# A change to a kernel

A Trainium2 kernel in raw Bass. Each change is traced through the code before it is run; then its result is given, and at the end why.

## The inputs

From the reference program:

~~~python
kernel_name = 'mk_flamingo_gated_d2_seqx_r8_f9cc7d'
~~~

The reference program's inputs, by name, type and shape:

~~~text
x: float32 [16, 64, 128]
ctx_1024: float32 [16, 64, 128]
fside_1xSxS2_0: float32 [1, 64, 64]
mask_BxS2_bk0: bool [16, 64]
g_xattn: float32 [2]
g_ffn: float32 [2]
L0_xattn_Wq: float32 [128, 128]
L0_xattn_bq: float32 [128]
L0_xattn_Wk: float32 [128, 128]
L0_xattn_bk: float32 [128]
L0_xattn_Wv: float32 [128, 128]
L0_xattn_bv: float32 [128]
L0_xattn_Wo: float32 [128, 128]
L0_xattn_bo: float32 [128]
L0_ffn_gate_w: float32 [8, 128]
L0_ffn_shared_gate: float32 [256, 128]
L0_ffn_shared_up: float32 [256, 128]
L0_ffn_shared_down: float32 [128, 256]
L0_ffn_r_gate: float32 [8, 256, 128]
L0_ffn_r_up: float32 [8, 256, 128]
L0_ffn_r_down: float32 [8, 128, 256]
L1_xattn_in_proj_w: float32 [384, 128]
L1_xattn_in_proj_b: float32 [384]
L1_xattn_out_proj_w: float32 [128, 128]
L1_xattn_out_proj_b: float32 [128]
L1_ffn_wi_w: float32 [512, 128]
L1_ffn_wo_w: float32 [128, 512]
L1_ffn_lora_As: float32 [8, 16, 128]
L1_ffn_lora_Bs: float32 [8, 512, 16]
L1_ffn_top_k_indices: int32 [2]
L1_ffn_top_k_values: float32 [2]
~~~

## The kernel

This version passes the check below. Parts that the changes do not touch are left out, as marked.

~~~python
from contextlib import ExitStack
import concourse.bass as bass
from concourse import mybir
F32 = mybir.dt.float32
BF16 = mybir.dt.bfloat16
U32 = mybir.dt.uint32
I32 = mybir.dt.int32
ALU = mybir.AluOpType
ACT = mybir.ActivationFunctionType
AX = mybir.AxisListType
B, S, D = 16, 64, 128
H, DK = 16, 8
T = B * S
P = 128
TILES = T // P
CH = 2
TPC = TILES // CH
TC = T // CH
PIECES = 4
TPP = TILES // PIECES
PAIRS = B // 2
# ... lines 22 to 24 left out
E, F = 8, 256
SLOT_TILES = TILES + E - 1
ROW_TILES = E * TILES + SLOT_TILES - TILES
GROUPS = [(0, 4), (4, 6), (6, 8)]
# ... lines 29 to 34 left out
NEG = -3.4028234663852886e38
WK, WV, BK, BV, BQ = 0, D, 2 * D, 2 * D + 1, 2 * D + 2
WQ, WO, WGATE = 2 * D + 3, 3 * D + 3, 4 * D + 3
ATT_COLS = 4 * D + 3 + E
ID, ONESX, W8, THR, TRI8, JT = 0, 128, 192, 200, 208, 272
HM = JT + 16
REG, JP = HM + H // 2, HM + H // 2 + E
# ... lines 42 to 46 left out
def mid_bcast(ap, n):
    dims = [list(d) for d in ap.ap]
    return bass.AP(ap.tensor, ap.offset, dims[:1] + [[0, n]] + dims[1:])
def build(nc, x_in, ctx_in, att0, att1, consts, constb, rows, shared, rgu, rdn, ffn1, lora, topi,
          bias, mask, tok_ids, empty_in, out):
    with ExitStack() as ctx:
        def sb(name, shape, dt=F32):
            return ctx.enter_context(nc.sbuf_tensor(name, shape, dt))
        def sem(name):
            return ctx.enter_context(nc.semaphore(name))
        bank = [ctx.enter_context(nc.psum_tensor(f"bank{i}", [P, 512], F32)) for i in range(8)]
        xs_dram = nc.dram_tensor("sorted_rows", [ROW_TILES * P, ROW], F32).ap()
        y_dram = nc.dram_tensor("routed_rows", [T, D], F32).ap()
# ... lines 60 to 66 stand in the diff
        wdn = sb("wdn", [P, E * 2 * D])
        wf1 = sb("wf1", [P, 2 * F1])
        tki = sb("tki", [1, TOPK], I32)
        msk = sb("msk", [P, PAIRS, S], mybir.dt.uint8)
        bia = sb("bia", [P, S])
        empty = sb("empty", [P, ROW])
        bm = wsh[:, 0:PAIRS * S].rearrange("p (a k) -> p a k", a=PAIRS)
        tg = sb("tg", [P, 4])
        zb = sb("zb", [P, 32], BF16)
        xr = [sb(f"xr{i}", [P, TILES, D]) for i in range(2)]
        xres = [xr[0], xr[1], xr[0], xr[1], xr[0]]
        xb = sb("xb", [P, TILES, D])
        xn = sb("xn", [P, TILES, D])
        xnT = sb("xnT", [P, T])
        st = sb("st", [P, TILES, 6])
        mv = sb("mv", [P, TILES, 2])
        ve = sb("ve", [P, TILES])
        nhalf = sb("nhalf", [P, TILES])
        rstd = sb("rstd", [P, TILES])
# ... lines 86 to 100 left out
        hsT = big[:, 0:2 * T].rearrange("p (f t) -> p f t", f=2)
        XS = big[:, 2 * T:2 * T + SLOT_TILES * ROW].rearrange("p (j c) -> p j c", c=ROW)
        o = 2 * T + SLOT_TILES * ROW
        ys = big[:, o:o + SLOT_TILES * D].rearrange("p (j c) -> p j c", c=D)
        yg = big[:, o + SLOT_TILES * D:o + SLOT_TILES * D + T].rearrange("p (i c) -> p i c", c=D)
        h1T = big[:, 0:FB1 * T].rearrange("p (f t) -> p f t", f=FB1)
        r0 = big[:, FB1 * T:FB1 * T + 2 * TC].rearrange("p (a t) -> p a t", a=2)
        r1 = big[:, FB1 * T + 2 * TC:FB1 * T + 4 * TC].rearrange("p (a t) -> p a t", a=2)
        weff = wgu[:, 0:TOPK * F1].rearrange("p (k f) -> p k f", k=TOPK)
        eq = sb("eq", [P, TILES, E])
        wv = sb("wv", [P, TILES, E])
# ... lines 112 to 117 stand in the diff
        nt = sb("nt", [P, E])
# ... lines 119 to 127 stand in the diff
        teo = sb("teo", [1, SLOT_TILES], I32)
        tbj = sb("tbj", [1, SLOT_TILES, E])
        tbf = sb("tbf", [1, SLOT_TILES])
        row0f = sb("row0f", [1, SLOT_TILES])
        row0 = sb("row0", [1, SLOT_TILES], I32)
        xs = Pe[:, :, :].rearrange("p a b -> p (a b)")[:, 0:TILES * ROW].rearrange("p (i c) -> p i c", c=ROW)
        tnh, gac = Sa, Sx
        xsT = sb("xsT", [P, 2, P])
        o = o + SLOT_TILES * D + T
        hr = big[:, o:o + 2 * F].rearrange("p (a f) -> p a f", a=2)
# ... lines 138 to 144 stand in the diff
            sem, ("d_sh", "d_rgu", "d_rdn", "d_f1", "d_bm", "d_top", "d_lora"))
        d_empty, d_tok, d_init, d_kx, d_scat, d_yscat, d_out = map(
            sem, ("d_empty", "d_tok", "d_init", "d_kx", "d_scat", "d_yscat", "d_out"))
        d_yg = [sem(f"d_yg{a}") for a in range(PIECES)]
        d_xs = [sem(f"d_xs{i}") for i in range(SLOT_TILES)]
        s_zq, s_zv, s_nh, s_kx0, s_kx1, s_kxa = map(sem, ("s_zq", "s_zv", "s_nh", "s_kx0", "s_kx1", "s_kxa"))
        v_chain, a_chain, g_chain = sem("v_chain"), sem("a_chain"), sem("g_chain")
        s_tg, s_bvb, s_ob, s_bo, s_xb = map(sem, ("s_tg", "s_bvb", "s_ob", "s_bo", "s_xb"))
        s_kp, s_kt, s_vp, s_ve, s_qp, s_qt = map(sem, ("s_kp", "s_kt", "s_vp", "s_ve", "s_qp", "s_qt"))
        s_ve_, s_pow, s_nmr, s_xnv, s_xna, s_xT, s_xnT = map(
            sem, ("s_var", "s_pow", "s_nmr", "s_xnv", "s_xna", "s_xT", "s_xnT"))
# ... lines 156 to 162 stand in the diff
        s_t1, s_xsT, s_gu, s_rt, s_rh, s_t2, s_hT, s_y, s_ys = map(
            sem, ("s_t1", "s_xsT", "s_gu", "s_rt", "s_rh", "s_t2", "s_hT", "s_y", "s_ys"))
        s_wl, s_we, s_z, s_r1, s_h1, s_dn, s_fin = map(
            sem, ("s_wl", "s_we", "s_z", "s_r1", "s_h1", "s_dn", "s_fin"))
        XT_BANK = [(2, 3, 4, 5), (7,) * 4, (2, 3, 6, 7), (7,) * 4]
        K_BANK, V_BANK = [(0, 1), (5, 6)], [(6, 7), (0, 1)]
# ... lines 169 to 176 stand in the diff
        RES_X2, RES_L1 = PIECES, 2 * PIECES
        block = ctx.enter_context(nc.Block())
        def tiles(c):
            return slice(c * TPC, (c + 1) * TPC)
        def cols(c, n=TC):
            return slice(c * n, (c + 1) * n)
        def piece(a):
# ... lines 184 to 189 stand in the diff
        def _(sp):
            for c in range(CH):
                sp.dma_start(ctxT[:, cols(c)], ctx_in[:, cols(c)]).then_inc(d_ctx[c], 16)
                sp.dma_start(xr[0][:, tiles(c), :], x_in.rearrange("(i p) d -> p i d", p=P)[:, tiles(c), :])\
                    .then_inc(d_x[c], 16)
            sp.dma_start(row[:, :], bass.AP(rows.tensor, rows.offset, [[0, P], [1, ROW_COLS]])).then_inc(d_row, 16)
            sp.dma_start(tki[:, :], topi).then_inc(d_top, 16)
            sp.dma_start(empty[:, :], empty_in).then_inc(d_empty, 16)
            sp.dma_start(wsh[:, :], shared).then_inc(d_sh, 16)
            sp.dma_start(wgu[:, :], rgu).then_inc(d_rgu, 16)
            sp.dma_start(wdn[:, :], rdn).then_inc(d_rdn, 16)
            sp.wait_ge(d_empty, 16)
            e = empty[:, :]
            sp.dma_start(xs_dram.rearrange("(k p) c -> p k c", p=P),
                         bass.AP(e.tensor, e.offset, [list(e.ap[0]), [0, ROW_TILES], [1, ROW]])).then_inc(d_init, 16)
            sp.dma_start(wat[1][:, :], att1).then_inc(d_att1, 16)
            for r in range(2):
                sp.dma_start(bia[S * r:S * r + S, :], bias).then_inc(d_bm, 16)
                m = mask[r:r + 1, :]
                sp.dma_start(msk[S * r:S * r + S, :, :],
                             bass.AP(m.tensor, m.offset, [[0, S], [2 * S, PAIRS], [1, S]])).then_inc(d_bm, 16)
            sp.dma_start(wf1[:, :], ffn1).then_inc(d_f1, 16)
            sp.wait_ge(s_T, UNITS)
            sp.dma_start(xs[:, :, D:ROW].bitcast(U32), tok_ids.rearrange("p (i c) -> p i c", c=4)).then_inc(d_tok, 16)
            sp.wait_ge(d_top, 16)
            sp.wait_ge(s_S, UNITS)
            for k in range(TOPK):
                i = sp.value_load(tki[0:1, k:k + 1], min_val=0, max_val=E - 1)
# ... lines 218 to 230 stand in the diff
            for h in range(H):
                r = slice(h * DK, (h + 1) * DK)
                sp.dma_start(Kx[r, h % HH, :], KT[r, :]).then_inc(d_kx, 16)
            sp.wait_ge(d_yscat, 16 * SLOT_TILES)
            for a in range(PIECES):
                sp.dma_start(yg[:, piece(a), :], y_dram.rearrange("(i p) d -> p i d", p=P)[:, piece(a), :])\
                    .then_inc(d_yg[a], 16)
            for a in range(PIECES):
                sp.wait_ge(s_fin, a + 1)
                sp.dma_start(out.rearrange("(i p) d -> p i d", p=P)[:, piece(a), :], xres[4][:, piece(a), :])\
                    .then_inc(d_out, 16)
            sp.wait_ge(d_out, 16 * PIECES)
        @block.gpsimd
        def _(pool):
            links = [0]
            def link(ins):
                links[0] += 1
                ins.then_inc(g_chain, 1)
                pool.wait_ge(g_chain, links[0])
# ... lines 250 to 252 left out
            def rstd_of(q, a):
                pool.wait_ge(s_ve_, stat_count(q, a))
                w = piece(a)
                pool.tensor_tensor(rstd[:, w], ve[:, w], nhalf[:, w], ALU.pow).then_inc(s_pow, 1)
            def residual_base(layer, c):
# ... lines 258 to 262 left out
                pool.tensor_tensor(xb[:, tiles(c), :], xres[2 * layer][:, tiles(c), :],
                                   mid_bcast(bo[:, :], TPC), ALU.add).then_inc(s_xb, 1)
# ... lines 265 to 268 left out
            for n, w in enumerate((cols(1, TPP * P), cols(1))):
                pool.wait_ge(s_kt, n + 1)
                for h in range(HH):
                    if h == (2, 0)[n]:
                        rstd_of(0, 2 + n)
                    if n == 1 and h == HH // 2:
                        pool.memset(Vx[:, HH:B, :, :], 0.0).then_inc(s_zv, 1)
                    m = cst[:, HM + h:HM + h + 1]
                    pool.tensor_tensor(Kx[:, h, w], KT[:, w],
                                       bass.AP(m.tensor, m.offset, [list(m.ap[0]), [0, w.stop - w.start]]), ALU.mult)\
# ... lines 279 to 286 stand in the diff
            w = slice(*GROUPS[0])
            pool.wait_ge(s_score, 1)
            pool.tensor_tensor(xs[:, w, 0:D], xn[:, w, :], last_bcast(score[:, w], D), ALU.mult).then_inc(s_xs0, 1)
            pool.wait_ge(d_init, 16)
            pool.wait_ge(d_tok, 16)
            pool.wait_ge(s_xs0, 1)
            pool.wait_ge(s_slot, 1)
# ... lines 294 to 297 left out
            for g in range(1, len(GROUPS)):
                pool.wait_ge(s_slot, g + 1)
# ... lines 300 to 302 left out
            for j in range(SLOT_TILES):
                pool.wait_ge(s_ys, j + 1)
                pool.indirect_dma_start(out=y_dram,
                                        out_offset=bass.IndirectOffsetOnAxis(ap=XS.bitcast(U32)[:, j, D:D + 1], axis=0),
                                        in_=ys[:, j, :], in_offset=None,
                                        bounds_check=T - 1, oob_is_err=False).then_inc(d_yscat, 16)
            for a in range(PIECES):
                rstd_of(2, a)
            for u in range(UNITS + 5):
                if u < UNITS:
# ... lines 313 to 315 left out
                    pool.tensor_tensor(Sx[:, u % 2, :].rearrange("p (h k) -> p h k", h=HH),
                                       Sa[:, u % 2, :].rearrange("p (h k) -> p h k", h=HH),
                                       last_bcast(mx[:, u % 4, :], S), ALU.subtract).then_inc(s_sub, 1)
# ... lines 319 to 323 left out
        def _(act):
            act.dma_start(wat[0][:, :], att0).then_inc(d_att0, 16)
            act.dma_start(cst[:, :], consts).then_inc(d_cst, 16)
            act.dma_start(cstb[:, :].bitcast(mybir.dt.uint16), constb).then_inc(d_cst, 16)
            act.wait_ge(s_zb, 1)
            act.activation(tg[:, :], zb[:, 0:4], ACT.Tanh)
            def k_evac(layer, c):
                act.wait_ge(s_kp, CH * layer + c + 1)
                if layer == 1 and c == 0:
                    act.wait_ge(s_kx0, HH - ACT_HEADS)
                    act.wait_ge(s_kx1, 2 * HH)
# ... lines 335 to 341 stand in the diff
                ins.then_inc(s_xna, 1)
            def xnT_evac(q, a):
                act.wait_ge(s_xT, PIECES * q + a + 1)
                act.activation(xnT[:, cols(a, TPP * P)], bank[XT_BANK[q][a]][:, 0:TPP * P], ACT.Copy).then_inc(s_xnT, 1)
            def shared_tanh(n):
                act.wait_ge(s_shp, n + 1)
                if n >= 2:
                    act.wait_ge(s_shh, n - 1)
# ... lines 350 to 370 left out
            def attention(layer):
                for u in range(UNITS + 1):
# ... lines 373 to 378 left out
                    if u >= 1:
                        w = u - 1
                        act.wait_ge(s_T, U)
                        act.activation(PT[:, 4 * (w % 2):4 * (w % 2) + 4, cols(w // 2, P)],
                                       bank3(2 + w % 2, 4), ACT.Copy).then_inc(s_pt, 1)
                    q = 2 * layer + 1
                    if u == 1 - layer:
                        normalise(2 * layer, 3)
                    if u == 0 and layer == 0:
                        xnT_evac(0, 2)
                    if u == 2:
# ... lines 390 to 401 stand in the diff
                        normalise(q, 1)
                if layer == 0:
                    score_tanh(0)
                    normalise(q, 2)
                    xnT_evac(q, 2)
# ... lines 407 to 432 left out
            for h in range(HH - ACT_HEADS, HH):
                act.activation(Kx[:, h, w], KT[:, w], ACT.Copy, scale=cst[:, HM + h:HM + h + 1]).then_inc(s_kxa, 1)
# ... lines 435 to 437 left out
            act.activation(tg[:, :], row[:, GATES:GATES + 4], ACT.Tanh).then_inc(s_tg, 1)
            normalise(0, 2)
            attention(0)
            for j in range(SLOT_TILES + 2):
                if j < SLOT_TILES:
# ... lines 443 to 445 left out
                    act.activation(xsT[:, j % 2, :], bank[j % 2][:, 0:P], ACT.Copy).then_inc(s_xsT, 1)
                if 1 <= j <= SLOT_TILES:
                    w = j - 1
                    act.wait_ge(s_gu, w + 1)
                    act.wait_ge(s_shh, 4)
                    if w >= 2:
                        act.wait_ge(s_rh, w - 1)
                    act.activation(tnh[:, w % 2, 0:F], bank[2 + w % 2][:, 0:F], ACT.Tanh, scale=0.5).then_inc(s_rt, 1)
                if j >= 2:
# ... lines 455 to 458 left out
                    act.activation(hrT[:, w % 2, :], bank[4 + w % 2][:, 0:F], ACT.Copy).then_inc(s_hT, 1)
# ... lines 460 to 468 left out
        def _(dve):
            links = [0]
            def link(ins):
                links[0] += 1
                ins.then_inc(v_chain, 1)
                dve.wait_ge(v_chain, links[0])
            def stats(q, a):
# ... lines 476 to 483 left out
                dve.tensor_scalar(ve[:, w], mv[:, w, 1], EPS, None, ALU.add).then_inc(s_ve_, 1)
            def mean_rstd(q, a):
                dve.wait_ge(s_pow, stat_count(q, a))
                w = piece(a)
                dve.scalar_tensor_tensor(out=nmr[:, w], in0=mv[:, w, 0], scalar=-1.0,
                                         in1=rstd[:, w], op0=ALU.mult, op1=ALU.mult).then_inc(s_nmr, 1)
            def normalise(q, a):
                mean_rstd(q, a)
                i = a * TPP
                dve.tensor_scalar(xn[:, i, :], xres[q][:, i, :], mv[:, i, 0:1], rstd[:, i:i + 1],
                                  ALU.subtract, ALU.mult).then_inc(s_xnv, 1)
            def bias_cols(layer):
                dve.tensor_scalar(bvb[:, :], ident, 0.0, wat[layer][:, BV:BV + 1], ALU.mult, ALU.add).then_inc(s_bvb, 1)
            def bias_out(layer):
# ... lines 498 to 500 left out
                dve.tensor_scalar(bo[:, :], bo[:, :], tg[:, layer:layer + 1], None, ALU.mult).then_inc(s_bo, 1)
            def v_evac(c):
                dve.wait_ge(s_vp, CH + c + 1)
# ... lines 504 to 510 left out
            def q_evac(layer, a):
                dve.wait_ge(s_qp, PIECES * layer + a + 1)
                for hh in range(2):
                    w = slice(hh * P // 2, (hh + 1) * P // 2)
                    dve.tensor_scalar(QT[w, hh, cols(a, TPP * P)], bank[Q_BANK[layer][a]][w, 0:TPP * P],
                                      wat[layer][w, BQ:BQ + 1], SCALE, ALU.add, ALU.mult).then_inc(s_qt, 1)
            def unit(layer, u):
# ... lines 518 to 520 left out
                if layer == 0:
# ... lines 522 to 524 left out
                    dve.tensor_tensor(Sx[:, u % 2, :].rearrange("p (h k) -> p h k", h=HH), ps,
                                      last_bcast(mx[:, u % 4, :], S), ALU.subtract).then_inc(s_sub, 1)
                else:
# ... lines 528 to 530 left out
                    dve.tensor_tensor(sa, ps, mid_bcast(bm[:, u // 2, :], HH), ALU.add).then_inc(s_add, 1)
                    dve.wait_ge(s_add, u + 1)
                    dve.tensor_reduce(mx[:, u % 4, :], sa, AX.X, ALU.max).then_inc(s_mx, 1)
            def norm(layer, bp):
                dve.wait_ge(s_av, PAIRS * layer + bp + 1)
# ... lines 536 to 538 left out
            def add_out(layer, a):
                dve.wait_ge(s_op, PAIRS * layer + TPP * (a + 1))
                dve.wait_ge(s_xb, CH * layer + a // 2 + 1)
                dve.scalar_tensor_tensor(out=xres[2 * layer + 1][:, piece(a), :],
                                         in0=bank[6][:, 0:TPP * D].rearrange("p (i d) -> p i d", i=TPP),
                                         scalar=tg[:, layer:layer + 1], in1=xb[:, piece(a), :],
                                         op0=ALU.mult, op1=ALU.add).then_inc(s_res, 1)
# ... lines 546 to 549 left out
            def pick(g):
                t0, t1 = GROUPS[g]
                w, n = slice(t0, t1), t1 - t0
                lg = bank[LG_BANK[g]][:, 0:n * E].rearrange("p (i e) -> p i e", e=E)
                dve.wait_ge(s_lg, g + 1)
                dve.tensor_reduce(lmax[:, w], lg, AX.X, ALU.max).then_inc(s_lmax, 1)
                dve.wait_ge(s_lmax, g + 1)
                link(dve.tensor_tensor(eq[:, w, :], lg, last_bcast(lmax[:, w], E), ALU.is_equal))
                link(dve.tensor_tensor(wv[:, w, :], eq[:, w, :], mid_bcast(cst[:, W8:W8 + E], n), ALU.mult))
                link(dve.tensor_reduce(fmx[:, w], wv[:, w, :], AX.X, ALU.max))
# ... lines 560 to 567 stand in the diff
                t0, t1 = GROUPS[g]
# ... lines 569 to 578 stand in the diff
                link(dve.tensor_reduce(nt[0:1, :], cmp8[0:1, :, :], AX.X, ALU.add))
                link(dve.tensor_tensor(nt8[0:1, :, :], mid_bcast(nt[0:1, :], E),
                                       cst[0:1, TRI8:TRI8 + 64].rearrange("p (a b) -> p a b", a=E), ALU.mult))
                link(dve.tensor_reduce(endt[0:1, :], nt8[0:1, :, :], AX.X, ALU.add))
                link(dve.tensor_tensor(tej[:, :, :], mid_bcast(endt[0:1, :], SLOT_TILES),
                                       last_bcast(cst[0:1, JT:JT + SLOT_TILES], E), ALU.is_le))
                link(dve.tensor_reduce(tef[:, :], tej[:, :, :], AX.X, ALU.add))
                link(dve.tensor_tensor(tbj[:, :, :], tej[:, :, :], mid_bcast(nt[0:1, :], SLOT_TILES), ALU.mult))
                link(dve.tensor_reduce(tbf[:, :], tbj[:, :, :], AX.X, ALU.add))
# ... lines 588 to 590 left out
                dve.scalar_tensor_tensor(out=row0[:, :], in0=tef[:, :], scalar=float(T),
                                         in1=row0f[:, :], op0=ALU.mult, op1=ALU.add).then_inc(s_te, 1)
            def attention(layer, step):
                q = 2 * layer + 1
                for bp in range(PAIRS):
                    unit(layer, 2 * bp)
                    if bp == 0 and layer == 0:
                        stats(0, 3)
                    if bp == 0 and layer == 1:
# ... lines 600 to 606 stand in the diff
                        q_evac(layer, 1)
                        if layer == 0:
                            normalise(0, 3)
                            dve.wait_ge(s_tg, 1)
                            dve.wait_ge(d_row, 16)
                            bias_out(0)
                    if bp >= 2:
                        norm(layer, bp - 2)
                    if bp in (4, 6):
                        residual(layer, (bp - 4) // 2)
                if layer == 0:
                    residual(0, 2)
# ... lines 619 to 632 stand in the diff
                        step(n)
                else:
                    norm(1, 6)
                    residual(1, 2)
                    norm(1, 7)
# ... lines 638 to 642 left out
            def shared_step(n):
                c, f = n // 2, n % 2
                g, up = SH_BANKS[n]
# ... lines 646 to 648 left out
                dve.scalar_tensor_tensor(out=hsT[:, f, cols(c)], in0=gac[:, n % 2, :], scalar=0.5,
                                         in1=bank[up][:, :], op0=ALU.mult, op1=ALU.mult).then_inc(s_shh, 1)
            def ffn1_step(s):
# ... lines 652 to 656 left out
                dve.scalar_tensor_tensor(out=h1T[:, f, cols(c)], in0=r1[:, s % 2, :], scalar=row[:, TOPV + 1:TOPV + 2],
                                         in1=r0[:, s % 2, :], op0=ALU.mult, op1=ALU.add).then_inc(s_h1, 1)
# ... lines 659 to 667 left out
            for h in range(HH - ACT_HEADS):
                dve.tensor_scalar(Kx[:, h, w], KT[:, w], cst[:, HM + h:HM + h + 1], None, ALU.mult).then_inc(s_kx0, 1)
            dve.wait_ge(s_zq, 1)
            dve.wait_ge(d_att0, 16)
            bias_cols(0)
            q_evac(0, 0)
            dve.wait_ge(d_x[1], 16)
# ... lines 675 to 685 stand in the diff
                    dve.wait_ge(s_rt, j + 1)
                    link(dve.scalar_tensor_tensor(out=gac[:, j % 2, 0:F], in0=tnh[:, j % 2, 0:F], scalar=1.0,
                                                  in1=g[:, 0:F], op0=ALU.add, op1=ALU.mult))
                    if j >= 2:
# ... lines 690 to 703 stand in the diff
            for k in range(TOPK):
                dve.wait_ge(s_wl, k + 1)
                if k == 0:
                    dve.wait_ge(d_f1, 16)
                dve.tensor_tensor(weff[:, k, :], bank[4 + k][:, :], wf1[:, 0:F1], ALU.add).then_inc(s_we, 1)
            for a in range(PIECES):
                dve.wait_ge(d_yg[a], 16)
                dve.scalar_tensor_tensor(out=xres[2][:, piece(a), :], in0=yg[:, piece(a), :], scalar=tg[:, 2:3],
                                         in1=xb[:, piece(a), :], op0=ALU.mult, op1=ALU.add).then_inc(s_res, 1)
# ... lines 713 to 721 left out
            for a in range(PIECES):
                dve.wait_ge(s_dn, a + 1)
                dve.scalar_tensor_tensor(out=xres[4][:, piece(a), :],
                                         in0=bank[DN_BANK[a]][:, 0:TPP * D].rearrange("p (i d) -> p i d", i=TPP),
                                         scalar=tg[:, 3:4], in1=xres[3][:, piece(a), :],
                                         op0=ALU.mult, op1=ALU.add).then_inc(s_fin, 1)
        @block.tensor
        def _(pe):
            def mm(o, l, r, first=True, last=True, **k):
                return pe.matmul(o, l, r, start=first, stop=last, **k)
            def keep_warm(b, n):
                for _ in range(n):
                    mm(bank[b][0:32, :].rearrange("p (a c) -> p a c", c=32), zb[:, :], mid_bcast(zb[:, :], TC // 32))
            def k_proj(layer, chunks=range(CH)):
                for c in chunks:
                    if layer == 0:
                        pe.wait_ge(d_ctx[c], 16)
                    elif c == 0:
                        pe.wait_ge(d_att1, 16)
                        pe.wait_ge(s_slot, 2)
                    else:
                        pe.wait_ge(s_res, PIECES)
                    mm(bank[K_BANK[layer][c]][:, :], wat[layer][:, WK:WK + D], ctxT[:, cols(c)]).then_inc(s_kp, 1)
# ... lines 745 to 752 left out
            def out_bias(layer):
                if layer == 1:
                    pe.wait_ge(s_ys, SLOT_TILES)
                pe.wait_ge(s_bvb, layer + 1)
                mm(bank[OB_BANK[layer]][:, 0:D], bvb[:, :], wat[layer][:, WO:WO + D]).then_inc(s_ob, 1)
            def xn_transpose(q, a):
                n = PIECES * q + a + 1
# ... lines 760 to 770 stand in the diff
            def q_proj(layer, a):
                pe.wait_ge(s_xnT, PIECES * 2 * layer + a + 1)
                mm(bank[Q_BANK[layer][a]][:, 0:TPP * P], wat[layer][:, WQ:WQ + D], xnT[:, cols(a, TPP * P)])\
                    .then_inc(s_qp, 1)
            def scores(layer, u):
# ... lines 776 to 787 left out
            def transposes(layer, u):
                U = UNITS * layer + u
                if u == 1:
                    pe.wait_ge(s_qt, 2 * (PIECES * layer + 2))
# ... lines 792 to 797 left out
            def values(layer, bp):
                pe.wait_ge(s_pt, UNITS * layer + 2 * bp + 2)
                pe.wait_ge(s_ve, CH * layer + bp // (PAIRS // CH) + 1)
                if layer == 0 and bp < 2:
                    pe.wait_ge(s_qt, 2 * (3 + bp))
                if bp >= 2:
                    pe.wait_ge(s_oT, PAIRS * layer + bp - 1)
# ... lines 805 to 818 left out
            def out_proj(layer, bp):
                pe.wait_ge(s_oT, PAIRS * layer + bp + 1)
                if layer == 1 and bp == 0:
                    pe.wait_ge(s_qt, 2 * (PIECES + 3))
                if bp % TPP == 0 and bp:
                    pe.wait_ge(s_res, (0, RES_L1)[layer] + bp // TPP)
                k = bp % TPP
                mm(bank[6][:, k * D:(k + 1) * D], oT[:, bp * P:(bp + 1) * P], wat[layer][:, WO:WO + D]).then_inc(s_op, 1)
            def attention(layer, step):
                q = 2 * layer + 1
                if layer == 1:
                    pe.wait_ge(d_kx, 16 * H)
                    pe.wait_ge(s_ve, 2 * CH)
                for bp in range(PAIRS + 1):
# ... lines 833 to 837 left out
                    if bp % TPP == 0 and bp < PAIRS:
                        pe.wait_ge(s_qt, 2 * (PIECES * layer + bp // TPP + 1))
                    if layer == 0:
                        if bp == 0:
                            pe.wait_ge(s_kx0, HH - ACT_HEADS)
                            pe.wait_ge(s_kxa, ACT_HEADS)
                            pe.wait_ge(s_kt, CH)
# ... lines 845 to 848 left out
                    for hh in range(2):
# ... lines 850 to 859 left out
                        if bp == PAIRS and hh == 1:
                            pe.wait_ge(s_xnT, PIECES * q + 1)
# ... lines 862 to 871 left out
                    if bp >= 2:
                        values(layer, bp - 2)
                    if bp >= 3:
                        out_proj(layer, bp - 3)
                    if bp == 7:
                        xn_transpose(q, 0)
                if layer == 0:
# ... lines 879 to 894 stand in the diff
                    k_proj(1, (1,))
# ... lines 896 to 901 stand in the diff
                    out_proj(1, 6)
                    step(0)
                    step(1)
                    out_proj(1, 7)
                    xn_transpose(q, 2)
            pe.wait_ge(s_zb, 1)
            keep_warm(2, 9)
# ... lines 909 to 914 left out
            def shared_up(n, halves=(0, 1)):
# ... lines 916 to 920 left out
                if n == 1:
                    pe.wait_ge(s_pt, UNITS)
                    pe.wait_ge(s_oT, PAIRS - 1)
                if n == 2:
                    pe.wait_ge(s_shh, 1)
                if n == 3:
                    pe.wait_ge(s_kt, 2 * CH)
                pe.wait_ge(s_xnT, PIECES + 2 * c + 2)
# ... lines 929 to 932 left out
            def ffn1_up(s):
                c, f = s // FB1, s % FB1
                pe.wait_ge(s_xnT, PIECES * 3 + 2 * c + 2)
# ... lines 936 to 940 left out
                if s == 2:
                    pe.wait_ge(s_oT, 2 * PAIRS)
                if s >= 3:
                    pe.wait_ge(s_h1, s - 2)
                for k in range(TOPK):
                    ins = mm(bank[2 * (s % 3) + k][:, :], weff[:, k, f * P:(f + 1) * P], xnT[:, cols(c)])
                ins.then_inc(s_z, 1)
            def logits(g):
                t0, t1 = GROUPS[g]
                if g == 0:
                    pe.wait_ge(s_sub, UNITS)
                if g == 1:
# ... lines 953 to 1007 stand in the diff
                if j >= 3:
                    w = j - 3
                    e = first_col[w]
                    pe.wait_ge(s_hT, w + 1)
                    if w == 0:
                        pe.wait_ge(s_shh, 4)
                    if w >= 2:
                        pe.wait_ge(s_ys, w - 1)
                    for f in range(2):
                        ins = mm(bank[6 + w % 2][:, 0:D], hrT[:, w % 2, f * P:(f + 1) * P],
# ... lines 1018 to 1030 stand in the diff
            pe.wait_ge(d_lora, 32)
            pe.wait_ge(s_hT, SLOT_TILES)
            for k in range(TOPK):
                r = slice(32 * k, 32 * k + RANK)
                mm(bank[4 + k][:, :], lor[r, 0:D], lor[r, D:D + F1]).then_inc(s_wl, 1)
            pe.wait_ge(s_bo, 2)
            keep_warm(6, 16)
# ... lines 1038 to 1058 left out
def pack(a):
# ... lines 1060 to 1068 left out
            consts[p, o:o + DK] = 1.0
    consts[:, W8:W8 + E] = np.arange(E, 0, -1)
    consts[:, REG:REG + E] = np.arange(E) * T
    consts[:, JP:JP + 16] = np.arange(16) * P
    consts[:, THR:THR + 8] = np.arange(8) * P
    consts[:, TRI8:TRI8 + 64] = np.tril(np.ones((E, E))).reshape(-1)
# ... lines 1075 to 1082 stand in the diff
    init[:, D] = 4 * T + np.arange(P)
    pad = np.zeros((D, E), np.float32)
    return {
        "x_in": a["x"].reshape(T, D),
        "ctx_in": a["ctx_1024"].reshape(T, D).T,
        "att0": np.concatenate([a["L0_xattn_Wk"].T, a["L0_xattn_Wv"].T, col(a["L0_xattn_bk"]), col(a["L0_xattn_bv"]),
                                col(a["L0_xattn_bq"]), a["L0_xattn_Wq"].T, a["L0_xattn_Wo"].T,
# ... lines 1090 to 1110 left out
def kernel(**inputs):
# ... lines 1112 to 1118 left out
    for name in _ORDER:
        a = _np.ascontiguousarray(packed[name])
        arrays[name] = a
        args.append(nc.dram_tensor(name, a.shape, _mybir.dt.from_np(a.dtype), kind="ExternalInput").ap())
# ... lines 1123 to 1126 left out
~~~

## The check

Each version is built for the chip and then run in the instruction-level simulator with its race detector on. The run must end, and the outputs must be finite and agree with the reference within bounds. A version can fail by a data race, a semaphore race, a deadlock, NaN or inf, wrong values, a read of memory that it has not written, or a refusal by the build. The simulator fills memory that was never written with NaN and refuses most reads of bytes that still belong to an earlier tile.

## Change 1, to the kernel above

~~~diff
--- before.py
+++ after.py
@@ -60,7 +60,7 @@
         ctxT = sb("ctxT", [P, T])
         wat = [sb("wat0", [P, ATT_COLS]), sb("wat1", [P, ATT_COLS])]
         cst = sb("cst", [P, CONST_COLS])
-        cstb = sb("cstb", [P, 2 * P], BF16)
+        cstb = sb("cstb", [P, 2 * P + E], BF16)
         row = sb("row", [P, ROW_COLS])
         wsh = sb("wsh", [P, 3 * F])
         wgu = sb("wgu", [P, E * 2 * F])
@@ -112,6 +112,7 @@
         lmax = sb("lmax", [P, TILES])
         fmx = sb("fmx", [P, TILES])
         oh = sb("oh", [P, TILES, E], BF16)
+        ohs = sb("ohs", [P, len(GROUPS), E], BF16)
         th = sb("th", [P, TILES])
         score = sb("score", [P, TILES])
         cmp8 = sb("cmp8", [P, E, 8])
@@ -119,9 +120,7 @@
         nt8 = sb("nt8", [P, E, 8])
         base = sb("base", [P, E])
         endt = sb("endt", [P, E])
-        sl = sb("sl", [P, TILES, E])
         slo = sb("slo", [P, TILES, E])
-        slotf = sb("slotf", [P, TILES])
         slot = sb("slot", [P, TILES], U32)
         tej = sb("tej", [1, SLOT_TILES, E])
         tef = sb("tef", [1, SLOT_TILES])
@@ -138,7 +137,7 @@
         hrT = big[:, o + 2 * F:o + 4 * F].rearrange("p (a f) -> p a f", a=2)
         ident = cst[:, ID:ID + P]
         onesx = cst[:, ONESX:ONESX + 64].rearrange("p (a c) -> p a c", a=2)
-        tri, ones_bf = cstb[:, 0:P], cstb[:, P:2 * P]
+        tri, ones_bf, region = cstb[:, 0:P], cstb[:, P:2 * P], cstb[:, 2 * P:2 * P + E]
         d_att0, d_att1, d_cst, d_row = map(sem, ("d_att0", "d_att1", "d_cst", "d_row"))
         d_ctx, d_x = [sem(f"d_ctx{c}") for c in range(CH)], [sem(f"d_x{c}") for c in range(CH)]
         d_sh, d_rgu, d_rdn, d_f1, d_bm, d_top, d_lora = map(
@@ -156,7 +155,8 @@
         s_S, s_add, s_mx, s_sub, s_exp, s_T, s_pt, s_av, s_oT, s_op, s_res = map(
             sem, ("s_S", "s_add", "s_mx", "s_sub", "s_exp", "s_T", "s_pt", "s_av", "s_oT", "s_op", "s_res"))
         s_zb = sem("s_zb")
-        s_score, s_xs0 = sem("s_score"), sem("s_xs0")
+        s_ohs = sem("s_ohs")
+        s_score, s_xs0, s_xnp = sem("s_score"), sem("s_xs0"), sem("s_xnp")
         s_lg, s_lmax, s_th, s_oh, s_pre, s_slot, s_te, s_xs = map(
             sem, ("s_lg", "s_lmax", "s_th", "s_oh", "s_pre", "s_slot", "s_te", "s_xs"))
         s_shp, s_sht, s_shh, s_sdn, s_shr = map(sem, ("s_shp", "s_sht", "s_shh", "s_sdn", "s_shr"))
@@ -169,8 +169,7 @@
         Q_BANK = XT_BANK[0::2]
         OB_BANK = (7, 6)
         SH_BANKS = [(1, 2), (3, 4), (1, 2), (6, 7)]
-        SD_BANK = (2, 3)
-        EARLY = 5
+        SD_BANK = (4, 3)
         DN_BANK = (6, 7, 0, 1)
         LG_BANK = (0, 5, 0)
         ACT_HEADS = 3
@@ -184,6 +183,8 @@
             return slice(a * TPP, (a + 1) * TPP)
         def stat_count(q, a):
             return PIECES * q + a + 1
+        def norm_count(q, a):
+            return PIECES * q + a + 1 - (2 if (q, a) >= (1, 2) else 0)
         def bank3(i, n):
             return bank[i][:, 0:n * (512 // n)].rearrange("p (a b) -> p a b", a=n)
         @block.sync
@@ -218,13 +219,11 @@
                 sp.dma_start(lor[32 * k:32 * k + RANK, :], lora[bass.ds(i, 1), :, :].rearrange("a r n -> (a r) n"))\
                     .then_inc(d_lora, 16)
             sp.wait_ge(s_te, 1)
-            def first_row(j):
-                return sp.value_load(row0[0:1, j:j + 1], min_val=0, max_val=(ROW_TILES - 1) * P)
-            first = [first_row(j) for j in range(EARLY)]
+            _, first = nc.values_load_multi_w_load_instructions(
+                row0[0:1, 0:SLOT_TILES], engines=[mybir.EngineType.SP], min_val=0, max_val=(ROW_TILES - 1) * P,
+                skip_runtime_bounds_check_because="the table clamps these values")
             sp.wait_ge(d_scat, 16 * TILES)
             for j in range(SLOT_TILES):
-                if j >= EARLY:
-                    first.append(first_row(j))
                 sp.dma_start(XS[:, j, :], xs_dram[bass.ds(first[j], P), :]).then_inc(d_xs[j], 16)
             sp.wait_ge(s_S, UNITS)
             sp.wait_ge(s_kt, 2 * CH)
@@ -279,8 +278,14 @@
                         .then_inc(s_kx1, 1)
             for c in range(CH):
                 residual_base(0, c)
-            for a in range(3):
+            for a in (0, 1):
                 rstd_of(1, a)
+                pool.wait_ge(s_pow, stat_count(1, a))
+                for i in range(a * TPP, (a + 1) * TPP):
+                    ins = pool.tensor_scalar(xn[:, i, :], xres[1][:, i, :], mv[:, i, 0:1], rstd[:, i:i + 1],
+                                             ALU.subtract, ALU.mult)
+                ins.then_inc(s_xnp, 1)
+            rstd_of(1, 2)
             def scatter(i):
                 pool.indirect_dma_start(out=xs_dram, out_offset=bass.IndirectOffsetOnAxis(ap=slot[:, i:i + 1], axis=0),
                                         in_=xs[:, i, :], in_offset=None).then_inc(d_scat, 16)
@@ -335,7 +340,7 @@
                 act.activation(KT[:, cols(c)], bank[K_BANK[layer][c]][:, :], ACT.Identity,
                                bias=wat[layer][:, BK:BK + 1]).then_inc(s_kt, 1)
             def normalise(q, a):
-                act.wait_ge(s_nmr, stat_count(q, a))
+                act.wait_ge(s_nmr, norm_count(q, a))
                 for i in range(a * TPP + (q + 1) % 2, (a + 1) * TPP):
                     ins = act.activation(xn[:, i, :], xres[q][:, i, :], ACT.Identity,
                                          bias=nmr[:, i:i + 1], scale=rstd[:, i:i + 1])
@@ -390,12 +395,10 @@
                         xnT_evac(2 * layer, 3)
                     if u in (2, 3, 6, 7) and layer == 0:
                         v_evac(u // 4, u % 2)
-                    if u == 11:
+                    if u == 11 and layer == 1:
                         normalise(q, 0)
                     if u == 14:
                         xnT_evac(q, 0)
-                    if u == 14 and layer == 0:
-                        normalise(q, 1)
                     if u == 15 and layer == 0:
                         xnT_evac(q, 1)
                     if u == 15 and layer == 1:
@@ -560,8 +563,8 @@
                 dve.tensor_tensor(oh[:, w, :], wv[:, w, :], last_bcast(fmx[:, w], E), ALU.is_equal).then_inc(s_oh, 1)
                 dve.wait_ge(s_th, g + 1)
                 dve.tensor_scalar(score[:, w], th[:, w], 0.5, 0.5, ALU.mult, ALU.add).then_inc(s_score, 1)
-                if g == 0:
-                    return
+            def scale_rows(g):
+                w = slice(*GROUPS[g])
                 dve.wait_ge(s_score, g + 1)
                 dve.tensor_tensor(xs[:, w, 0:D], xn[:, w, :], last_bcast(score[:, w], D), ALU.mult).then_inc(s_xs, 1)
             def place(g):
@@ -569,10 +572,15 @@
                 w, n = slice(t0, t1), t1 - t0
                 pre = bank[LG_BANK[g]][:, 64:64 + n * E].rearrange("p (i e) -> p i e", e=E)
                 dve.wait_ge(s_pre, g + 1)
-                link(dve.tensor_tensor(sl[:, w, :], pre, mid_bcast(cst[:, REG:REG + E], n), ALU.add))
-                link(dve.tensor_tensor(slo[:, w, :], sl[:, w, :], oh[:, w, :], ALU.mult))
-                link(dve.tensor_reduce(slotf[:, w], slo[:, w, :], AX.X, ALU.add))
-                dve.tensor_copy(slot[:, w], slotf[:, w]).then_inc(s_slot, 1)
+                link(dve.tensor_tensor(slo[:, w, :], pre, oh[:, w, :], ALU.mult))
+                with nc.allow_low_precision(reason="one whole number and zeros"):
+                    dve.tensor_reduce(slot[:, w], slo[:, w, :], AX.X, ALU.add).then_inc(s_slot, 1)
+            def sum_groups(g):
+                w = slice(0, GROUPS[g][0])
+                dve.wait_ge(s_oh, g)
+                with nc.allow_low_precision(reason="counts up to 8"):
+                    dve.tensor_reduce(ohs[:, g, :], oh[:, w, :].rearrange("p i e -> p e i"), AX.X, ALU.add)\
+                        .then_inc(s_ohs, 1)
             def tile_table():
                 cnt = bank[LG_BANK[-1]][0:1, 128:128 + E]
                 link(dve.tensor_tensor(cmp8[0:1, :, :], last_bcast(cnt, 8), mid_bcast(cst[0:1, THR:THR + 8], E), ALU.is_gt))
@@ -600,7 +608,7 @@
                         normalise(2, 3)
                     if bp in (1, 2):
                         q_evac(layer, bp + 1)
-                    if bp in (5, 7):
+                    if bp in (5, 7) and layer == 1:
                         mean_rstd(q, (bp - 5) // 2)
                     unit(layer, 2 * bp + 1)
                     if bp == 0:
@@ -619,14 +627,18 @@
                     pick(0)
                     mean_rstd(q, 2)
                     norm(0, 6)
+                    sum_groups(1)
                     place(0)
                     norm(0, 7)
                     residual(0, 3)
                     pick(1)
+                    sum_groups(2)
                     mean_rstd(q, 3)
                     place(1)
+                    scale_rows(1)
                     step(0)
                     pick(2)
+                    scale_rows(2)
                     place(2)
                     tile_table()
                     for n in range(1, 4):
@@ -675,11 +687,17 @@
             stats(0, 2)
             normalise(0, 2)
             attention(0, shared_step)
-            dve.wait_ge(d_att1, 16)
-            bias_cols(1)
-            dve.wait_ge(d_bm, 64)
-            link(dve.tensor_scalar(bm[:, :, :], msk[:, :, :], NEG, None, ALU.mult))
-            link(dve.tensor_tensor(bm[:, :, :], bm[:, :, :], mid_bcast(bia[:, :], PAIRS), ALU.add))
+            def shared_out(c):
+                dve.wait_ge(s_sdn, c + 1)
+                dve.scalar_tensor_tensor(out=xb[:, tiles(c), :], in0=bank3(SD_BANK[c], TPC), scalar=tg[:, 2:3],
+                                         in1=xres[1][:, tiles(c), :], op0=ALU.mult, op1=ALU.add).then_inc(s_shr, 1)
+            def bias_mask():
+                dve.wait_ge(d_att1, 16)
+                bias_cols(1)
+                dve.wait_ge(d_bm, 64)
+                link(dve.tensor_scalar(bm[:, :, :], msk[:, :, :], NEG, None, ALU.mult))
+                link(dve.tensor_tensor(bm[:, :, :], bm[:, :, :], mid_bcast(bia[:, :], PAIRS), ALU.add))
+            shared_out(0)
             for j in range(SLOT_TILES + 2):
                 if j < SLOT_TILES:
                     g = bank[2 + j % 2]
@@ -690,14 +708,13 @@
                         dve.wait_ge(s_t2, j - 1)
                     dve.scalar_tensor_tensor(out=hr[:, j % 2, :], in0=gac[:, j % 2, 0:F], scalar=0.5,
                                              in1=g[:, F:2 * F], op0=ALU.mult, op1=ALU.mult).then_inc(s_rh, 1)
+                if j == 1:
+                    bias_mask()
                 if j >= 2:
                     w = j - 2
                     dve.wait_ge(s_y, w + 1)
                     dve.tensor_copy(ys[:, w, :], bank[6 + w % 2][:, 0:D]).then_inc(s_ys, 1)
-            for c in range(CH):
-                dve.wait_ge(s_sdn, c + 1)
-                dve.scalar_tensor_tensor(out=xb[:, tiles(c), :], in0=bank3(SD_BANK[c], TPC), scalar=tg[:, 2:3],
-                                         in1=xres[1][:, tiles(c), :], op0=ALU.mult, op1=ALU.add).then_inc(s_shr, 1)
+            shared_out(1)
             for c in range(CH):
                 v_evac(c)
             bias_out(1)
@@ -760,11 +777,12 @@
                 if q % 2:
                     if a:
                         pe.wait_ge(s_xnT, n - 1)
-                    if q == 1 and a == 3:
-                        keep_warm(XT_BANK[q][a], 3)
                 else:
                     pe.wait_ge(s_xnv, PIECES * (q // 2) + a + 1)
-                pe.wait_ge(s_xna, n)
+                if q == 1 and a < 2:
+                    pe.wait_ge(s_xnp, a + 1)
+                else:
+                    pe.wait_ge(s_xna, norm_count(q, a))
                 for k in range(TPP):
                     ins = pe.transpose(bank[XT_BANK[q][a]][:, k * P:(k + 1) * P], xn[:, a * TPP + k, :], ident)
                 ins.then_inc(s_xT, 1)
@@ -879,16 +897,17 @@
                     out_proj(0, 5)
                     logits(0)
                     values(0, 6)
+                    ranks(0)
                     values(0, 7)
-                    ranks(0)
+                    xn_transpose(q, 2)
+                    out_proj(0, 6)
                     step(0, (0,))
-                    out_proj(0, 6)
-                    xn_transpose(q, 2)
+                    out_proj(0, 7)
+                    logits(1)
                     step(0, (1,))
-                    logits(1)
-                    out_proj(0, 7)
                     step(1)
                     ranks(1)
+                    keep_warm(XT_BANK[q][3], 2)
                     xn_transpose(q, 3)
                     k_proj(1, (0,))
                     logits(2)
@@ -896,6 +915,7 @@
                     ranks(2)
                     step(2)
                     step(3)
+                    shared_down(0)
                 else:
                     xn_transpose(q, 1)
                     values(1, 7)
@@ -953,55 +973,66 @@
                     pe.wait_ge(s_oT, PAIRS)
                 if g == 2:
                     pe.wait_ge(s_slot, 1)
+                n = t1 - t0
+                pre = bank[LG_BANK[g]][:, 64:64 + n * E].rearrange("p (i e) -> p i e", e=E)
+                mm(pre, ones_bf, mid_bcast(region, n), skip_group_check=True)
+                if g:
+                    pe.wait_ge(s_ohs, g)
+                    mm(pre, ones_bf, mid_bcast(ohs[:, g, :], n), first=False, skip_group_check=True)
+                if g == len(GROUPS) - 1:
+                    mm(bank[LG_BANK[g]][:, 128:128 + E], ones_bf, ohs[:, g, :], first=False, skip_group_check=True)
                 pe.wait_ge(s_xnT, PIECES + t1 // TPP)
                 for i in range(t0, t1):
                     ins = mm(bank[LG_BANK[g]][:, (i - t0) * E:(i - t0 + 1) * E], xnT[:, i * P:(i + 1) * P],
-                             wat[0][:, WGATE:WGATE + E])
+                             wat[0][:, WGATE:WGATE + E], first=False, skip_group_check=True)
                 ins.then_inc(s_lg, 1)
             def ranks(g):
                 t0, t1 = GROUPS[g]
                 n = t1 - t0
                 flat = lambda ap: ap.rearrange("p i e -> p (i e)")
                 pre = bank[LG_BANK[g]][:, 64:64 + n * E]
+                cnt = bank[LG_BANK[g]][:, 128:128 + E]
                 pe.wait_ge(s_oh, g + 1)
-                ins = mm(pre, tri, flat(oh[:, t0:t1, :]), skip_group_check=True)
+                ins = mm(pre, tri, flat(oh[:, t0:t1, :]), first=False, skip_group_check=True)
                 for s in range(1, n):
                     ins = mm(pre[:, s * E:n * E], ones_bf, flat(oh[:, t0:t1 - s, :]), first=False, skip_group_check=True)
-                for i in range(t0):
-                    ins = mm(pre.rearrange("p (i e) -> p i e", e=E), ones_bf, mid_bcast(oh[:, i, :], n),
-                             first=False, skip_group_check=True)
                 if g == len(GROUPS) - 1:
-                    for i in range(TILES):
-                        ins = mm(bank[LG_BANK[g]][:, 128:128 + E], ones_bf, oh[:, i, :], first=(i == 0), last=(i == TILES - 1))
+                    for i in range(t0, t1):
+                        ins = mm(cnt, ones_bf, oh[:, i, :], first=False, skip_group_check=True)
                 ins.then_inc(s_pre, 1)
+            def shared_down(c):
+                pe.wait_ge(s_shh, (2, 4)[c])
+                for i in range(TPC):
+                    t = c * TPC + i
+                    for f in range(2):
+                        ins = mm(bank[SD_BANK[c]][:, i * D:(i + 1) * D], hsT[:, f, t * P:(t + 1) * P],
+                                 wsh[:, 2 * F + f * D:2 * F + (f + 1) * D], first=(f == 0), last=(f == 1))
+                ins.then_inc(s_sdn, 1)
             attention(0, shared_up)
             pe.wait_ge(d_rgu, 16)
             pe.wait_ge(d_rdn, 16)
             pe.wait_ge(s_te, 1)
             pe.wait_ge(s_kt, 2 * CH)
-            keep_warm(0, 3)
-            first_col = {}
+            _, first_col = nc.values_load_multi_w_load_instructions(
+                teo[0:1, 0:SLOT_TILES], engines=[mybir.EngineType.PE], min_val=0, max_val=(E - 1) * 2 * D,
+                skip_runtime_bounds_check_because="the table clamps these values")
+            keep_warm(0, 14)
             for j in range(SLOT_TILES + 3):
                 if j < SLOT_TILES:
                     pe.wait_ge(d_xs[j], 16)
                     if j == 1:
                         pe.wait_ge(s_shh, 3)
-                    if j >= 2:
-                        pe.wait_ge(s_xsT, j - 1)
                     pe.transpose(bank[j % 2][:, 0:P], XS[:, j, 0:D], ident).then_inc(s_t1, 1)
                 if 1 <= j <= SLOT_TILES:
                     w = j - 1
-                    e = pe.value_load(teo[0:1, w:w + 1], min_val=0, max_val=(E - 1) * 2 * D)
-                    first_col[w] = e
+                    e = first_col[w]
                     pe.wait_ge(s_xsT, w + 1)
-                    if w >= 2:
-                        pe.wait_ge(s_rh, w - 1)
                     mm(bank[2 + w % 2][:, :], xsT[:, w % 2, :], wgu[:, bass.ds(e * 2, 2 * F)]).then_inc(s_gu, 1)
                 if 2 <= j <= SLOT_TILES + 1:
                     w = j - 2
                     pe.wait_ge(s_rh, w + 1)
-                    if w >= 2:
-                        pe.wait_ge(s_hT, w - 1)
+                    if w == 0:
+                        pe.wait_ge(s_shr, 1)
                     for f in range(2):
                         ins = pe.transpose(bank[4 + w % 2][:, f * P:(f + 1) * P], hr[:, w % 2, f * P:(f + 1) * P], ident)
                     ins.then_inc(s_t2, 1)
@@ -1018,13 +1049,7 @@
                                  wdn[:, bass.ds(e + f * D, D)], first=(f == 0), last=(f == 1))
                     ins.then_inc(s_y, 1)
             pe.wait_ge(s_rh, SLOT_TILES)
-            for c in range(CH):
-                for i in range(TPC):
-                    t = c * TPC + i
-                    for f in range(2):
-                        ins = mm(bank[SD_BANK[c]][:, i * D:(i + 1) * D], hsT[:, f, t * P:(t + 1) * P],
-                                 wsh[:, 2 * F + f * D:2 * F + (f + 1) * D], first=(f == 0), last=(f == 1))
-                ins.then_inc(s_sdn, 1)
+            shared_down(1)
             for c in range(CH):
                 v_proj(1, c)
             out_bias(1)
@@ -1075,8 +1100,10 @@
     consts[:, JT:JT + 16] = np.arange(16)
     consts[np.arange(P), HM + np.arange(P) % (P // 2) // DK] = 1.0
     one = 0x3F80
-    constb = np.full((P, 2 * P), one, np.uint16)
+    constb = np.full((P, 2 * P + E), one, np.uint16)
     constb[:, 0:P] = np.triu(np.ones((P, P)), 1).astype(np.uint16) * one
+    constb[:, 2 * P:] = 0
+    constb[0, 2 * P:] = (np.arange(E, dtype=np.float32) * T).view(np.uint32) >> 16
     tok = np.zeros((P, TILES, 4), np.uint32)
     tok[:, :, 0] = np.arange(TILES)[None, :] * P + np.arange(P)[:, None]
     init = np.zeros((P, ROW), np.uint32)
~~~

### Trace

1. Hunks in order.
- `cstb` grows by E bf16 columns (`region`); `ohs` is new; `sl`, `slotf` go.
- New semaphores `s_ohs`, `s_xnp`. `SD_BANK` becomes (4, 3). `norm_count` is new.
- SP loads all `row0` values in one call.
- Pool normalises pieces (1,0), (1,1) into `xn`; ACT's `normalise` waits on `norm_count`; ACT and DVE drop those two pieces.
- DVE: `scale_rows` split from `pick`; `place` reduces straight into `slot`; `sum_groups` writes `ohs`; `shared_out(0)` moves before the slot loop, `bias_mask` to j == 1.
- PE: `xn_transpose` waits change; layer 0 tail reordered; `shared_down(0)` moves early; `logits` seeds `pre` and `cnt`; the slot loop loses waits on `s_xsT`, `s_rh`, `s_hT` and gains `s_shr`.
- `pack` writes `region` into row 0 of `constb`.

2. `norm_count`. `s_nmr` increments come from `mean_rstd`: q=0 gives 1 to 4, (1,0) and (1,1) are gone, (1,2) gives 5. The formula gives 4+2+1-2 = 5, (1,3) 6, (2,0) 7, (3,3) 14. `s_xna` loses the same two increments. `s_pow` keeps `stat_count`, and Pool still calls `rstd_of(1, a)` for 0, 1, 2. The counts agree.

3. Pool normalise. It reads `rstd` after `pool.wait_ge(s_pow, stat_count(1, a))`, and `mv`, `xres[1]` after `s_ve_` in `rstd_of`, which follows `stats` and the residual. All operands are SBUF, both pointer scalars fp32. Does it overwrite `xn` piece 0 before `xn_transpose(0, 0)` read it? The residual needs `s_op`, which PE issues after that transpose. `s_xnp` sits on the last of two instructions, which write different tiles. Pool's later read of `xn[:, 0:4]` follows `s_score` 1, downstream of `s_xnp` 2 through transpose, `s_xnT` and `s_lg`. Ordered.

4. PSUM written-bits. The Trainium skill, PSUM — Partial Sum Buffer, states that a first matmul clears the bits of the whole bank on the quadrants written, and that a later matmul overwrites where the bit is clear and adds where it is set. In `logits(g)`, `mm(pre, ones_bf, mid_bcast(region, n))` is the only first matmul and covers 128 partitions. Logit columns 0 to 31 (g=0) are clear, so they are overwritten. `pre` at columns 64 to 95 (g=0) or 64 to 79 then accumulates the `tri` terms, and for g=1 and g=2 `ohs` before them. For g=2, `cnt` at 128 to 135 is overwritten by the `ohs[:, 2]` sum (tiles 0 to 5), and `ranks(2)` adds tiles 6, 7.

5. Does another first matmul hit bank 0 or 5 between `logits` and `ranks`? Between `logits(0)` and `ranks(0)` stands `values(0, 6)`; its bank is left out, but DVE reads bank 0 in `pick(0)` at that time. Between `logits(1)` and `ranks(1)` stand `step(0, (1,))` and `step(1)`, banks 2, 3, 4. Between `logits(2)` and `ranks(2)` stands `k_proj(1, (1,))`, bank `K_BANK[1][1]` = 6. `k_proj(1, (0,))` writes bank 5 after `s_slot` 2. No printed write clears the bits.

6. Bank conflicts in `ranks`. PE writes `pre` after `s_oh` g+1, which follows DVE's reads of `lg`. ACT's `score_tanh` body is left out; `place` reads after `s_pre`. The new seed in `logits(2)` follows `s_slot` 1, now attached to the reduce after the linked read of `pre`; DVE also waited `s_th` 1 in `pick(0)`. Bank 0 is free.

7. Values. `region` holds e·1024 in row 0 only, exact in bf16, so the ones matmul gives e·T. `ohs` counts reach 6. `slo` has one nonzero per token, below 8192, written into U32 under `allow_low_precision`; a conversion on output already occurs in `row0`. `ohs[:, 0]` is never read because of `if g`. `cstb` is loaded under `d_cst` before attention.

8. Deadlock in the reordered tail. DVE: `pick(0)`, `mean_rstd(1,2)`, `norm(0,6)`, `sum_groups(1)`, `place(0)`, `norm(0,7)`, `residual(0,3)`, `pick(1)`. PE supplies `values(0,6)`, `ranks(0)`, `values(0,7)`, `xn_transpose(1,2)` (needs `s_xna` 5), `out_proj(0,6)`, `out_proj(0,7)` (needs `s_oT` 8), `logits(1)` (needs `s_ohs` 1, `s_xnT` 7). Each need is met earlier on its producer. `step(0, (0,))` needs `s_xnT` 6. `logits(2)` needs `s_ohs` 2, raised just after `pick(1)`. `shared_down(0)` needs `s_shh` 2, from DVE `step(1)`, which needs only PE `step(1)`. The ACT order after `xnT_evac(q, 2)` is left out.

9. `keep_warm(7, 2)` writes bank 7 after `ranks(1)`. ACT's last read, `xnT_evac(1, 2)`, raised `s_xnT` 7, awaited in `logits(1)`. The transposes that follow overwrite. Safe.

10. `scale_rows(1)` now follows `place(1)`. Pool waits `s_slot` g+1; the following lines are left out, and `s_xs` keeps its increments in the same order. In the old code `s_xs` preceded `s_slot` on DVE; with the new order for g=1 a Pool relying on `s_slot` alone would race; the semaphore is still incremented, and its waiter is not printed. For g=2 the scale precedes `place(2)`.

11. Bank 4. `shared_down(0)` writes it after `s_shh` 2, attached to the read of `bank[up]` = 4 in step 1; ACT's tanh reads the gate bank 3. `shared_out(0)` reads after `s_sdn` 1; the w=0 transpose waits `s_shr` 1. `xb` tiles 0 to 3 were last read by `add_out`, awaited through `s_res`. `shared_down(1)` writes bank 3 after `s_rh` 15; its last use was w=13.

12. Removed waits. Transpose j overwrites the bank of j-2; iteration j-1 waited `s_xsT` w+1 = j-1. For j=2 that is 1, for j=14 it is 13. The gate matmul w at j=w+1 needs `s_rh` w-1; iteration j-1 had w' = w-2 and waited w-1, valid from w=2. Transpose w at j=w+2 needs `s_hT` w-1; iteration w+1 had w' = w-2 and waited w-1. All three are implied.

13. `bias_mask`. `bm` is `wsh[:, 0:512]`, the up weights, since PAIRS·S = 512 = 2F. `shared_down` reads `wsh[:, 512:768]`, disjoint. The last reader of the up weights is PE `step(3)`; DVE at j == 1 has waited `s_rt` 2, downstream of later PE work. `bvb` was read by `out_bias(0)` long before.

14. Register loads. Each call loads SLOT_TILES = 15 values after `s_te` 1. SP held 5 early and now holds 15; PE loaded one value per iteration of the slot loop and now loads all 15 before it. The Trainium skill does not say how many registers a sequencer offers, and nothing printed shows a refusal.

15. Weighing. No fault follows from the printed lines. The riskiest new access is accumulation across `logits` and `ranks`, closed by the single first `mm(pre, ones_bf, mid_bcast(region, n), ...)` and `pe.wait_ge(s_oh, g + 1)`. Residual risks are the unprinted Pool wait of step 10 and build checks of steps 7 and 14. The forecast is a pass.

Verdict before the run: it passes the check (chance of passing: 62 in 100).

### Result

The version passed the check. It also gave the right result on a Trainium2 chip.

## Why change 1 passed

A near version failed with a data race:

~~~text
PsumBankConflict: PSUM bank conflict (core 0): DVE READ(bank0) and the earlier PE WRITE(bank0) both use PSUM bank 0, partitions 0-31, and nothing orders them: the earlier instruction is PE instruction #392 and engine DVE is only synchronized with PE instructions through #390.
Prior Instruction I-2168 :  PE Matmult out=[dt.float32@bank0_set+128:[[512, 128], [1, 8]]] in=[dt.bfloat16@oh_set+56:[[64, 128], [1, 8]], dt.bfloat16@cstb_set+128:[[264, 128], [1, 128]]] start_tensor_calc=False stop_tensor_calc=True tile_size=(128, 128) tile_position=(0, 0)  update:S[s_cnt]++1
[cut]
~~~

From that version to this one:

~~~diff
--- before.py
+++ after.py
@@ -156,5 +156,5 @@
             sem, ("s_S", "s_add", "s_mx", "s_sub", "s_exp", "s_T", "s_pt", "s_av", "s_oT", "s_op", "s_res"))
         s_zb = sem("s_zb")
-        s_ohs, s_cnt = sem("s_ohs"), sem("s_cnt")
+        s_ohs = sem("s_ohs")
         s_score, s_xs0, s_xnp = sem("s_score"), sem("s_xs0"), sem("s_xnp")
         s_lg, s_lmax, s_th, s_oh, s_pre, s_slot, s_te, s_xs = map(
@@ -584,5 +584,4 @@
             def tile_table():
                 cnt = bank[LG_BANK[-1]][0:1, 128:128 + E]
-                dve.wait_ge(s_cnt, 1)
                 link(dve.tensor_tensor(cmp8[0:1, :, :], last_bcast(cnt, 8), mid_bcast(cst[0:1, THR:THR + 8], E), ALU.is_gt))
                 link(dve.tensor_reduce(nt[0:1, :], cmp8[0:1, :, :], AX.X, ALU.add))
@@ -998,9 +997,8 @@
                 for s in range(1, n):
                     ins = mm(pre[:, s * E:n * E], ones_bf, flat(oh[:, t0:t1 - s, :]), first=False, skip_group_check=True)
-                ins.then_inc(s_pre, 1)
                 if g == len(GROUPS) - 1:
                     for i in range(t0, t1):
                         ins = mm(cnt, ones_bf, oh[:, i, :], first=False, skip_group_check=True)
-                    ins.then_inc(s_cnt, 1)
+                ins.then_inc(s_pre, 1)
             def shared_down(c):
                 pe.wait_ge(s_shh, (2, 4)[c])
~~~

The most fragile place is bank 0 in `ranks(2)`. PE writes `pre` (columns 64 to 79) and `cnt` (columns 128 to 135) there, and DVE's `place(2)` reads `pre` after `dve.wait_ge(s_pre, g + 1)`. The Trainium skill, PSUM — Partial Sum Buffer, states that two engines on one bank and quadrant collide even at disjoint columns.

This version holds because `ins.then_inc(s_pre, 1)` stands after the `cnt` loop, so for g=2 it sits on the matmul of tile 7, the last PE write of the group. Matmuls complete in program order, so that one wait covers `place(2)` and `tile_table`.

The near version raised `s_pre` before the two `cnt` matmuls and put `s_cnt` on the last. The message names that matmul: output `bank0_set+128`, 8 columns, input `oh_set+56` (tile 7·8), `S[s_cnt]++1`, PE #392. DVE was synchronized only through #390, two earlier, the last `pre` matmul. The DVE read is cut; it is likely the read of `pre` in `place(2)`, since `tile_table` waited `s_cnt`. Message and skill page agree. The near version on a chip: not run.

The old kernel was protected the same way, with `s_pre` after its `cnt` loop.

The trace in hindsight. One clause of step 8 is false: DVE's `step(1)` does not need only PE's `step(1)`, since on DVE it stands behind `pick(2)`, `place(2)` and `tile_table()`, which wait for PE's `logits(2)` and `ranks(2)`. PE issues both before `shared_down(0)`, so the step's conclusion stands. Steps 4 to 6 and 12 decided it. Step 6 says only "`place` reads after `s_pre`" and never checks that `s_pre` sits on the last `cnt` matmul, the line whose move broke the near version.

Steps 5 (bank of `values`), 6 (`score_tanh`), 8 (ACT order) and 10 (Pool's wait on `s_xs`) rested on left-out lines. Step 3 cites the body of `stats`, also left out; step 14 left the register count open. The run settles these: the build accepted the U32 reduce and both 15-value loads, no race or deadlock was reported, and the chip result was right.

To carry over. When matmuls write several column ranges of one PSUM bank and quadrant, check that what is awaited before a DVE or ACT read there covers the last of those matmuls that do not themselves wait for that read, as a semaphore attached to that matmul or to a later matmul does, and not merely the last writer of the columns being read.
